# A change to a kernel

A Trainium2 kernel in raw Bass. Each change is traced through the code before it is run; then its result is given, and at the end why.

## The inputs

From the reference program:

~~~python
kernel_name = 'mk_seq_preln_d2_jaxref_r4_8d7461'
~~~

The reference program's inputs, by name, type and shape:

~~~text
L0_attn_X: float32 [8, 512, 256]
L0_attn_w_G: float32 [8, 4, 256]
L0_attn_b_G: float32 [8, 4]
L0_attn_w_K: float32 [8, 64, 256]
L0_attn_w_V: float32 [8, 64, 256]
L0_attn_w_Q: float32 [8, 64, 256]
L0_attn_w_O: float32 [512, 256]
L0_attn_init_K_rec: float32 [4, 32, 64]
L0_attn_init_V_rec: float32 [4, 32, 64]
L0_ffn_ln1_weight: float32 [256]
L0_ffn_ln1_bias: float32 [256]
L0_ffn_ln2_weight: float32 [256]
L0_ffn_ln2_bias: float32 [256]
L0_ffn_qkv_weight: float32 [384, 256]
L0_ffn_proj_weight: float32 [256, 256]
L0_ffn_router_weight: float32 [256, 8]
L0_ffn_moe_w1: float32 [8, 256, 512]
L0_ffn_moe_w2: float32 [8, 512, 256]
L1_attn_WQ: float32 [16, 16, 256]
L1_attn_WK: float32 [16, 16, 256]
L1_attn_WV: float32 [16, 16, 256]
L1_attn_WO: float32 [256, 256]
L1_attn_gamma: float32 [256]
L1_attn_beta: float32 [256]
L1_ffn_w_gate: int32 [768, 256]
L1_ffn_w_up: int32 [768, 256]
L1_ffn_w_down: int32 [256, 768]
~~~

## The kernel

This version passes the check below. Parts that the changes do not touch are left out, as marked.

~~~python
from contextlib import ExitStack
import numpy as np
import concourse.bass as bass
from concourse import mybir
F32 = mybir.dt.float32
BF16 = mybir.dt.bfloat16
I32 = mybir.dt.int32
U32 = mybir.dt.uint32
ALU = mybir.AluOpType
ACT = mybir.ActivationFunctionType
AX = mybir.AxisListType
P = 128
NB, T, D = 8, 512, 256
NT = NB * T // P
TS = T // P
KC = D // P
EPS = 1e-5
H0, E0, L0, DK = 8, 4, 32, 64
WIN = L0 + T
# ... lines 20 to 22 left out
NE, FE = 8, 512
CAP = 1280
SLOTS = NE * CAP
# ... lines 26 to 29 left out
def bc(ap, shape):
    return ap.broadcast_to(shape)
class Chain:
    def __init__(self, eng, sem, base=0):
        self.eng, self.sem, self.base, self.n = eng, sem, base, 0
    def step(self, ins):
        self.n += 1
        ins.then_inc(self.sem, 1)
        self.eng.wait_ge(self.sem, self.base + self.n)
    def mark(self, ins):
        self.n += 1
        ins.then_inc(self.sem, 1)
        return self.n
    def after(self, n):
        self.eng.wait_ge(self.sem, self.base + n)
def pass_gate(k, eng):
    eng.sem_inc(k.gates_passed, 1)
class Kernel:
    def __init__(self, nc, a, out):
        self.nc, self.a, self.out = nc, a, out
        self.n = 0
        self.finished, self.stage_sems, self.stage = [], [], None
    def sb(self, ctx, name, shape, dt=F32):
        return ctx.enter_context(self.nc.sbuf_tensor(name, shape, dt))
    def ps(self, ctx, name, shape, dt=F32):
        return ctx.enter_context(self.nc.psum_tensor(name, shape, dt))
    def sem(self, ctx, name):
        s = ctx.enter_context(self.nc.semaphore(name))
        if ctx is self.stage:
            self.stage_sems.append(s)
        return s
# ... lines 61 to 65 left out
def build(nc, a, out):
    k = Kernel(nc, a, out)
    with ExitStack() as ctx:
        k.X = k.sb(ctx, "X", [P, NT, D])
        k.BST = k.sb(ctx, "BST", [P, NT, 6])
        k.mean = k.sb(ctx, "mean", [P, NT])
        k.rstd = k.sb(ctx, "rstd", [P, NT])
        k.ident = k.sb(ctx, "ident", [P, P])
        k.ones = k.sb(ctx, "ones", [P, P])
        k.mhalf = k.sb(ctx, "mhalf", [P, NT])
        k.stored = k.sem(ctx, "out_stored")
        k.ln_steps, k.ln_var, k.ln_root = k.sem(ctx, "ln_steps"), k.sem(ctx, "ln_var"), k.sem(ctx, "ln_root")
        k.gates_passed = k.sem(ctx, "gates_passed")
        k.rows_dram = nc.dram_tensor("token_rows", (NB * T, D), F32, kind="Internal").ap()
        k.xT_dram = nc.dram_tensor("x_turned", (P, KC, NB * T), F32, kind="Internal").ap()
        k.y_dram = nc.dram_tensor("expert_out", (SLOTS + P, D), F32, kind="Internal").ap()
        with ExitStack() as c1:
            k.Rec = k.sb(c1, "Rec", [P, NB, WIN, E0])
# ... lines 84 to 91 left out
        with ExitStack() as c2:
# ... lines 93 to 96 left out
            k.LG = k.sb(c2, "LG", [P, NB, TS, NE])
# ... lines 98 to 103 left out
            experts(k)
            retention(k, w)
        swiglu(k)
class RecurrenceWeights:
    def __init__(self, k, ctx):
        self.wg = k.sb(ctx, "wg", [P, KC, H0 * E0])
# ... lines 110 to 115 stand in the diff
        a = self.a
        sp.dma_start(self.wg[:, :, :], a["wg"].rearrange("(k p) n -> p k n", p=P)).then_inc(self.loaded, 16)
# ... lines 118 to 123 stand in the diff
        self.wo = k.sb(ctx, "wo", [P, 4, D])
        self.window_mask = k.sb(ctx, "window_mask", [P, E0 * 2 * L0])
        NQ = T // L0
        self.QT = [k.sb(ctx, f"QT{r}", [P, 2, NQ, 4, L0]) for r in range(2)]
        self.XS = k.sb(ctx, "XS", [P, KC, T])
        self.loaded, self.sel_loaded = k.sem(ctx, "w_weights"), k.sem(ctx, "w_sel_loaded")
        self.x_ready = k.sem(ctx, "w_x_ready")
        self.a = k.a
        self.k = k
    def load(self, sp):
        a = self.a
        sp.dma_start(self.wq[:, :, :], a["wq"].rearrange("(k p) n -> p k n", p=P)).then_inc(self.loaded, 16)
        sp.dma_start(self.wo[:, :, :], a["wo"].rearrange("(k p) n -> p k n", p=P)).then_inc(self.loaded, 16)
        sp.dma_start(self.window_mask[DK:P, :], a["mask"]).then_inc(self.loaded, 16)
        for r in range(2):
            sp.dma_start(self.QT[r][DK:P, :, :, :, :].rearrange("p g b h t -> p (g b h t)"), a["sel"]).then_inc(self.sel_loaded, 16)
    def load_turned(self, sp):
        sp.dma_start(self.XS[:, :, :], self.k.xT_dram[:, :, 0:T]).then_inc(self.x_ready, 16)
def setup(k, following):
    nc, a = k.nc, k.a
    with ExitStack() as ctx:
# ... lines 145 to 151 left out
        def _(sp):
            for n in range(NB):
                sp.dma_start(k.X[:, n * TS:(n + 1) * TS, :],
                             a["x"][n * T:(n + 1) * T, :].rearrange("(i p) c -> p i c", p=P)
                             ).then_inc(parts[n // (NB // 2)], 16)
            sp.dma_start(k.ident[:, :], a["ident"]).then_inc(const, 16)
# ... lines 158 to 160 left out
        def _(pool):
            nc.gpsimd.memset(k.mhalf[:, :], -0.5).then_inc(ones_set, 1)
            nc.gpsimd.memset(k.ones[:, :], 1.0).then_inc(ones_set, 1)
        @block.vector
        def _(dve):
            for n in range(2):
                dve.wait_ge(parts[n], 64)
                for t in range(n * NT // 2, (n + 1) * NT // 2):
                    nc.vector.bn_stats(k.BST[:, t, :], k.X[:, t, :]).then_inc(stats, 1)
def stats_steps(nc, chain, bst, mean, var, tmp, ready):
    me, mo, ve, vo = bst[:, :, 1], bst[:, :, 4], bst[:, :, 2], bst[:, :, 5]
    m1 = chain.mark(nc.vector.tensor_tensor(mean, me, mo, ALU.add))
    m2 = chain.mark(nc.vector.tensor_tensor(tmp, me, mo, ALU.subtract))
# ... lines 174 to 180 left out
    nc.vector.tensor_scalar(var, var, 1.0 / D, EPS, ALU.mult, ALU.add).then_inc(ready, 1)
class RowStats:
    def __init__(self, k, ctx):
        self.k, self.n = k, k.n
        self.tmp = k.sb(ctx, f"ln{k.n}_tmp", [P, NT])
        self.var = k.sb(ctx, f"ln{k.n}_var", [P, NT])
        k.n += 1
    def sums(self, dve):
        k = self.k
        chain = Chain(dve, k.ln_steps, self.n * 6)
        stats_steps(k.nc, chain, k.BST[:, :, :], k.mean[:, :], self.var[:, :], self.tmp[:, :], k.ln_var)
        assert chain.n == 6
# ... lines 193 to 196 left out
            k.nc.gpsimd.tensor_tensor(k.rstd[:, r], self.var[:, r], k.mhalf[:, r], ALU.pow).then_inc(k.ln_root, 1)
    def ready(self, eng, part):
        eng.wait_ge(self.k.ln_root, self.n * 2 + part + 1)
def normalise(k, dst, tile):
    return k.nc.vector.tensor_scalar(dst, k.X[:, bass.ds(tile, 1), :], k.mean[:, bass.ds(tile, 1)],
                                     k.rstd[:, bass.ds(tile, 1)], ALU.subtract, ALU.mult)
# ... lines 203 to 236 stand in the diff
        init_set = k.sem(ctx, "r_init_set")
        zero = k.sb(ctx, "zero_rows", [P, D])
# ... lines 239 to 460 stand in the diff
    QB = 32
    NQ = T // QB
    KW = 2 * L0
    SP2 = 2 * NQ
    NV = (NQ + 1 + 3) // 4
    made_at = {1: ("Q", 0), 2: ("Q", 1), 4: ("V", 0), 5: ("Q", 2), 6: ("Q", 3), 7: ("V", 1), 8: ("V", 2),
# ... lines 467 to 469 left out
    assert MADE == 8 + NV
    LAST_V = order.index(("V", NV - 1))
    scale = 1.0 / 8.0
    with ExitStack() as ctx:
        k.open_stage(ctx)
        wq, wo, window_mask, weights = w.wq, w.wo, w.window_mask, w.loaded
# ... lines 476 to 478 left out
        V = [k.sb(ctx, f"V{r}", [P, NQ + 1, DK]) for r in range(2)]
        mx = k.sb(ctx, "mx", [P, 2, 2])
        nm = k.sb(ctx, "nm", [P, 2, 2])
        sums = k.sb(ctx, "sums", [P, 4, 2])
# ... lines 483 to 510 left out
        class At:
            def __init__(self, j, s, lag):
                w = s - lag
                self.g = j * SP2 + w
                self.r, self.q = (w % SP2) // NQ, w % NQ
                self.t = j * 2 + w // NQ
                self.following = not (isinstance(self.t, int) and self.t == NB - 1)
# ... lines 518 to 527 left out
        def _(pool):
# ... lines 529 to 532 left out
            def cover(t):
                rows = k.Rec[DK:P, bass.ds(t, 1), :, :].rearrange("p a t e -> p (a t e)")
# ... lines 535 to 551 left out
        def _(pe):
# ... lines 553 to 557 left out
            def make(t, n, bank=psB, banks=1):
                what, part = order[n]
                pe.wait_ge(b_evac, t * MADE + n + 1 - min(n, banks - 1))
                if what == "Q":
                    pe.wait_ge(x_ready, t * 16 + 16)
                    pair, half = part // 2, part % 2
# ... lines 564 to 652 left out
            def turned(b):
                act.wait_ge(o_ready, b.g + 1 + 2)
                act.wait_ge(z_ready, b.t * TS + b.q // 4 + 1)
                nc.scalar.copy(YT[:, :, b.q * QB:(b.q + 1) * QB],
                               psO[b.q % 2][:, 0:P].rearrange("p (h t) -> p h t", h=4)).then_inc(y_evac, 1)
            def step(j, s, late):
                if late >= 0:
                    b = At(j, s, 0)
                    exponentials(b)
                if b3 := lagging(j, s, late, 3):
                    turned(b3)
                if late >= 0 and b.q in made_at and b.following:
                    made(b.t + 1, 1 - b.r, order.index(made_at[b.q]))
# ... lines 666 to 678 left out
            def normed(b):
                dve.wait_ge(e_done, b.g * 2 + 2 + 4)
                nc.vector.reciprocal(rs[:, b.q % 2, :], sums[:, b.q % 4, :]).then_inc(rs_done, 1)
                dve.wait_ge(rs_done, b.g + 1)
                for hg in range(2):
                    ins = nc.vector.tensor_scalar(probs[:, b.q % 4, hg, :], probs[:, b.q % 4, hg, :],
                                                  rs[:, b.q % 2, hg:hg + 1], None, ALU.mult)
                ins.then_inc(n_done, 1)
            def turned(b):
                dve.wait_ge(p_ready, b.g + 1 + 4)
                dve.wait_ge(o_ready, b.g + 1)
                nc.vector.tensor_copy(PT[:, b.q % 2, :, :, :], psP[b.q % 2][:, :, :, :]).then_inc(p_evac, 1)
# ... lines 691 to 698 left out
            def step(j, s, late):
                if late >= 0:
                    maxima(At(j, s, 0))
                if b1 := lagging(j, s, late, 1):
                    normed(b1)
                if b2 := lagging(j, s, late, 2):
                    turned(b2)
                b6 = lagging(j, s, late, 6)
                if b6 and b6.q % 4 == 3:
                    add(b6)
# ... lines 709 to 717 left out
        tmp, rstd = k.sb(ctx, "p_tmp", [P, TS]), k.sb(ctx, "p_rstd", [P, TS])
        XN = k.sb(ctx, "p_XN", [P, TS, D])
        XT = k.sb(ctx, "p_XT", [P, KC, T])
        psT = [k.ps(ctx, f"p_psT{c}", [P, T]) for c in range(KC)]
        psQ = [k.ps(ctx, f"p_psQ{s}", [P, QKVW]) for s in range(4)]
        weights = k.sem(ctx, "p_weights")
        steps, var_ready, root = k.sem(ctx, "p_steps"), k.sem(ctx, "p_var_ready"), k.sem(ctx, "p_root")
        xn_ready, t_ready, t_evac = k.sem(ctx, "p_xn_ready"), k.sem(ctx, "p_t_ready"), k.sem(ctx, "p_t_evac")
        q_ready, q_evac = k.sem(ctx, "p_q_ready"), k.sem(ctx, "p_q_evac")
        rows = RowStats(k, ctx)
# ... lines 728 to 798 left out
    S = NB
    G = 4
# ... lines 801 to 820 left out
        AT = k.sb(ctx, "o_AT", [P, 2, KC, P])
        mean, var = k.sb(ctx, "o_mean", [P, S]), k.sb(ctx, "o_var", [P, S])
        tmp, rstd = k.sb(ctx, "o_tmp", [P, S]), k.sb(ctx, "o_rstd", [P, S])
        XN = k.sb(ctx, "o_XN", [P, 4, D])
        XT = k.sb(ctx, "o_XT", [P, 2, KC, P])
        psA = [k.ps(ctx, f"o_psA{s}", [P, KC, P]) for s in range(2)]
        psH = [k.ps(ctx, f"o_psH{s}", [P, D]) for s in range(2)]
        psT = [k.ps(ctx, f"o_psT{s}", [P, KC, P]) for s in range(2)]
        psL = k.ps(ctx, "o_psL", [P, S, NE])
        weights, steps = k.sem(ctx, "a_weights"), k.sem(ctx, "a_steps")
# ... lines 831 to 837 left out
        xn_ready, t_ready, t_evac = k.sem(ctx, "a_xn_ready"), k.sem(ctx, "a_t_ready"), k.sem(ctx, "a_t_evac")
# ... lines 839 to 922 left out
            def turned(j, s):
                pe.wait_ge(xn_ready, j * S + s + 1)
                pe.wait_ge(t_evac, (j * S + s) * KC + KC)
                for c in range(KC):
                    mm = pe.transpose(psT[s % 2][:, c, :], XN[:, s % 4, c * P:(c + 1) * P], k.ident[:, :])
                mm.then_inc(t_ready, 1)
# ... lines 929 to 1024 left out
            def normed(j, s):
                dve.wait_ge(t_ready, j * S + s + 1)
                dve.wait_ge(row_stored[s % 4], j * 32 + (s // 4 * 16 + 16))
                hs = k.HS[:, bass.ds(j + s * TS, 1), :].rearrange("p a c -> p (a c)")
                nc.vector.tensor_scalar(XN[:, s % 4, :], hs, mean[:, s:s + 1], rstd[:, s:s + 1],
                                        ALU.subtract, ALU.mult).then_inc(xn_ready, 1)
# ... lines 1031 to 1074 left out
def route(k, following):
    nc, a = k.nc, k.a
    NA = SLOTS // P
    G = 8
    NG = NT * 2 // G
    with ExitStack() as ctx:
        k.open_stage(ctx)
        before = k.sb(ctx, "before", [P, P])
# ... lines 1083 to 1096 left out
        place = k.sb(ctx, "place", [P, 2, NT, 2])
        row_of = k.sb(ctx, "row_of", [P, 2, G, P])
        tile_of = k.sb(ctx, "tile_of", [P, 2, G, NA])
        psR = k.ps(ctx, "o_psR", [P, NT, NE])
        psI = k.ps(ctx, "o_psI", [P, NA])
        weights, steps = k.sem(ctx, "o_weights"), k.sem(ctx, "o_steps")
# ... lines 1103 to 1203 left out
def experts(k):
    nc, a = k.nc, k.a
    CH = 2 * P
# ... lines 1207 to 1213 left out
        XT = k.sb(ctx, "e_XT", [P, 2, KC, CH])
# ... lines 1215 to 1339 left out
    def __init__(self, k, ctx):
        self.wqkv = k.sb(ctx, "n_wqkv", [P, KC, 3 * D])
        self.wo = k.sb(ctx, "n_wo", [P, KC, D])
        self.gam, self.bet = k.sb(ctx, "n_gam", [P, KC]), k.sb(ctx, "n_bet", [P, KC])
        self.rotC, self.rotS = k.sb(ctx, "rotC", [P, TS, 2 * D]), k.sb(ctx, "rotS", [P, TS, 2 * D])
        self.causal = k.sb(ctx, "causal", [P, P])
        self.carry = k.sb(ctx, "carry", [P, KC, P])
        self.group = k.sb(ctx, "group", [P, KC, H1])
        self.parity = k.sb(ctx, "parity", [P, 2])
        self.loaded = k.sem(ctx, "n_weights")
        self.a = k.a
# ... lines 1351 to 1365 left out
def retention(k, w):
    nc, a = k.nc, k.a
    with ExitStack() as ctx:
# ... lines 1369 to 1371 left out
        weights = w.loaded
        cidx = k.sb(ctx, "cidx", [P, 2, 2], U32)
        YG = k.sb(ctx, "YG", [P, 2, 2, D])
        bst = k.sb(ctx, "n_bst", [P, 2, 6])
        stat = k.sb(ctx, "n_stat", [P, 2, 2])
        std, rstd = k.sb(ctx, "n_std", [P, 2, 1]), k.sb(ctx, "n_rstd", [P, 2, 1])
        XN = k.sb(ctx, "n_XN", [P, 2, D])
        XT = k.sb(ctx, "n_XT", [P, 2, KC, P])
# ... lines 1380 to 1382 left out
        V = k.sb(ctx, "n_V", [P, 2, D])
        Vpar = [k.sb(ctx, f"Vpar{par}", [P, 2, D]) for par in range(2)]
        KT = k.sb(ctx, "n_KT", [P, 2, KC, P])
        QT = k.sb(ctx, "n_QT", [P, 2, KC, P])
# ... lines 1387 to 1395 left out
        spread = k.sb(ctx, "n_spread", [P, H1, DH])
        RN = k.sb(ctx, "n_RN", [P, KC, P])
        RT = k.sb(ctx, "n_RT", [P, KC, P])
# ... lines 1399 to 1404 left out
        psR, psNew = psRS[:, 0, :, :], psRS[:, 1, :, :]
        psInv, psVar = psR, psQK[:, 0:H1]
        zeroed = k.sem(ctx, "n_zeroed")
        xn_ready, xt_ready, xt_evac = k.sem(ctx, "n_xn_ready"), k.sem(ctx, "n_xt_ready"), k.sem(ctx, "n_xt_evac")
# ... lines 1409 to 1431 left out
            def peeled(g):
                step(g // TS, g % TS, lambda d: 0 <= g + d < NT)
# ... lines 1434 to 1440 left out
        class Chunk:
            def __init__(self, i, s, lag):
                w = s + lag
                self.g, self.i, self.s, self.x = i * TS + w, i + w // TS, w % TS, w % 2
                self.pair = i * (TS // 2) + w // 2
                self.states = self.i * (TS - 1) + self.s
                self.adds = self.i * (TS - 2) + max(self.s - 1, 0)
                self.ends = self.s == TS - 1
# ... lines 1449 to 1451 left out
        def _(pe):
# ... lines 1453 to 1492 left out
            def from_state(c):
                pe.wait_ge(st_done, c.g + 2)
                for h in range(KC):
                    pe.matmul(psR[:, h, :], state[:, h, :], QT[:, c.x, h, :], start=(h == 0), stop=False,
                              skip_group_check=True)
            def from_chunk(c):
                pe.wait_ge(s_masked, c.g * 4 + 4 + 4)
                pe.wait_ge(vpar_ready, c.g + 1)
                for h in range(KC):
                    for par in range(2):
                        for r in range(4):
                            n = (h * 4 + r) * 2
                            mm = pe.matmul(psR[32 * r:32 * r + 32, h, :], Vpar[par][:, c.x, n * DH:(n + 2) * DH],
                                           ST[:, r, h, par, :], start=False, stop=(r == 3 and h == 1 and par == 1),
                                           skip_group_check=True)
# ... lines 1508 to 1533 left out
            def step(i, s, has):
                new, one, two, three = Chunk(i, s, 0), Chunk(i, s, -1), Chunk(i, s, -2), Chunk(i, s, -3)
# ... lines 1536 to 1557 left out
        def _(act):
# ... lines 1559 to 1563 left out
            act.wait_ge(weights, 16 * 10)
            act.wait_ge(zeroed, 3)
            def deviation(c):
                act.wait_ge(stat_ready, c.g + 1)
                act.wait_ge(xn_ready, c.g + 1)
                nc.scalar.activation(std[:, c.x, :], stat[:, c.x, 1:2], ACT.Sqrt, bias=eps[:, 0:1]).then_inc(std_ready, 1)
            def x_turned(c):
                act.wait_ge(xt_ready, c.g + 1)
                nc.scalar.copy(XT[:, c.x, :, :], psX[:, :, :]).then_inc(xt_evac, 1)
            def values(c):
                act.wait_ge(v_ready, c.g + 1)
                nc.scalar.copy(V[:, c.x, :], psV[:, :]).then_inc(v_evac, 1)
            def values_parted(c):
                act.wait_ge(v_evac, c.g + 2)
                for par in range(2):
                    def side(x):
                        return x.rearrange("p (g h d) -> p g h d", h=2, d=DH)[:, :, par, :]
                    ins = nc.scalar.copy(side(Vpar[par][:, c.x, :]), side(V[:, c.x, :]))
                ins.then_inc(vpar_ready, 1)
            def result_read(c):
                act.wait_ge(r_ready, c.g + 1)
                act.wait_ge(rn_ready, c.g + 1)
                nc.scalar.copy(R[:, c.x, :, :], psR[:, :, :]).then_inc(r_read, 1)
# ... lines 1587 to 1589 left out
            def inverse_spread(c):
                act.wait_ge(inverse_done, c.g + 1)
                nc.scalar.copy(spread[:, :, :], bc(inv[:, :].unsqueeze(2), [P, H1, DH])).then_inc(inv_spread, 1)
            def scaled(c):
                act.wait_ge(rn_ready, c.g + 1 + 2)
                for h in range(KC):
                    ins = nc.scalar.activation(RT[:, h, :], RN[:, h, :], ACT.Identity, bias=bet[:, h:h + 1],
                                               scale=gam[:, h:h + 1])
                ins.then_inc(rt_ready, 1)
            def keys_turned(c):
                act.wait_ge(x_ready, c.g + 2)
                for par in range(2):
                    ins = nc.scalar.activation(KT[:, par, :, :], psK[:, 0, :, :], ACT.Copy, scale=parity[:, par:par + 1])
                ins.then_inc(x_evac, 1)
            def queries_turned(c):
                nc.scalar.copy(QT[:, c.x, :, :], psK[:, 1, :, :]).then_inc(x_evac, 1)
            def step(i, s, has):
                new, one, two, three = Chunk(i, s, 0), Chunk(i, s, -1), Chunk(i, s, -2), Chunk(i, s, -3)
                if has(-3):
                    scaled(three)
# ... lines 1610 to 1617 stand in the diff
                if has(1):
                    x_turned(Chunk(i, s, 1))
                if has(-2):
                    inverse_spread(two)
# ... lines 1622 to 1627 stand in the diff
            k.clear_finished()
            pool.sem_inc(rot_ready, 1)
            pool.sem_inc(rows_used, 2)
            for par in range(2):
                nc.gpsimd.memset(Vpar[par][:, :, :], 0.0).then_inc(zeroed, 1)
            nc.gpsimd.memset(eps[:, :], EPS).then_inc(zeroed, 1)
            pool.wait_ge(zeroed, 3)
            def row(t, g):
                return t[:, bass.ds(g, 1), :].rearrange("p a c -> p (a c)")
            def gathered(c):
# ... lines 1638 to 1641 left out
                for j in range(2):
                    pool.indirect_dma_start(YG[:, c.x, j, :], None, k.y_dram[:, :],
                                            bass.IndirectOffsetOnAxis(ap=cidx[:, c.x, j:j + 1], axis=0)).then_inc(got[c.x], 16)
            def squared(c):
                pool.wait_ge(r_read, c.g + 2)
                pool.wait_ge(m_ready, c.g) if not isinstance(c.g, int) or c.g else None
                x = R[:, c.x, :, :]
                nc.gpsimd.tensor_tensor(sq[:, :, :], x, x, ALU.mult).then_inc(sq_ready, 1)
# ... lines 1650 to 1654 left out
            def step(i, s, has):
                if has(3):
                    gathered(Chunk(i, s, 3))
                if has(0):
                    rotated(Chunk(i, s, 0))
                if has(-2):
                    squared(Chunk(i, s, -2))
            stream(pool, step)
        @block.vector
        def _(dve):
# ... lines 1665 to 1669 left out
            dve.sem_inc(xn_ready, 2)
            dve.sem_inc(z_added, 3)
            dve.wait_ge(weights, 16 * 10)
# ... lines 1673 to 1685 left out
            def arrived(c, j):
# ... lines 1687 to 1690 left out
                ins = nc.vector.scalar_tensor_tensor(row(k.X, c.g), YG[:, c.x, j, :], row(k.prob, c.g)[:, j:j + 1], row(k.X, c.g),
# ... lines 1692 to 1707 left out
            def rotate(c):
# ... lines 1709 to 1711 left out
                for x in range(2):
                    def lane(y, z):
                        return y.rearrange("p (n two) -> p n two", two=2)[:, :, z]
                    ins = nc.vector.tensor_tensor(lane(m2[:, :], x), lane(psQK[:, :], 1 - x), lane(rotS[:, c.s, :], x), ALU.mult)
# ... lines 1716 to 1748 left out
            def step(i, s, has):
                new, one, two, three = Chunk(i, s, 0), Chunk(i, s, -1), Chunk(i, s, -2), Chunk(i, s, -3)
# ... lines 1751 to 1775 left out
def swiglu(k):
    nc, a = k.nc, k.a
    M = FF // P
    with ExitStack() as ctx:
# ... lines 1780 to 1782 left out
        XN = k.sb(ctx, "f_XN", [P, TS, D])
        XT = k.sb(ctx, "f_XT", [P, KC, T])
        SG = k.sb(ctx, "f_SG", [P, 2, T])
        HT = k.sb(ctx, "f_HT", [P, M, T])
        psT = [k.ps(ctx, f"f_psT{c}", [P, T]) for c in range(KC)]
        psG = [k.ps(ctx, f"f_psG{s}", [P, T]) for s in range(2)]
# ... lines 1789 to 1791 left out
        xn_ready, t_ready, t_evac = k.sem(ctx, "f_xn_ready"), k.sem(ctx, "f_t_ready"), k.sem(ctx, "f_t_evac")
        g_ready, g_done, u_done = k.sem(ctx, "f_g_ready"), k.sem(ctx, "f_g_done"), k.sem(ctx, "f_u_done")
        y_ready, y_added = k.sem(ctx, "f_y_ready"), k.sem(ctx, "f_y_added")
        rows = RowStats(k, ctx)
# ... lines 1796 to 1836 left out
        def _(act):
            act.sem_inc(t_evac, 2)
            act.sem_inc(g_done, 2)
            def turned(i):
                act.wait_ge(t_ready, i + 2)
                for c in range(KC):
                    nc.scalar.copy(XT[:, c, :], psT[c][:, :]).then_inc(t_evac, 1)
            def gates(i):
                for m in range(M):
                    act.wait_ge(g_ready, (i * M + m) * 2 + 1)
                    act.wait_ge(u_done, i * M + m + 1)
                    nc.scalar.activation(SG[:, m % 2, :], psG[m % 2][:, :], ACT.Silu, scale=QSCALE).then_inc(g_done, 1)
# ... lines 1849 to 1861 left out
        def _(dve):
# ... lines 1863 to 1867 left out
            def normed(i):
                dve.wait_ge(t_ready, i + 1)
                for u in range(TS):
                    normalise(k, XN[:, u, :], i * TS + u).then_inc(xn_ready, 1)
            def hidden(i):
                for m in range(M):
                    dve.wait_ge(g_ready, (i * M + m) * 2 + 2)
                    dve.wait_ge(g_done, i * M + m + 1 + 2)
                    dve.wait_ge(y_ready, i * TS + TS)
                    nc.vector.scalar_tensor_tensor(HT[:, m, :], psU[m % 2][:, :], QSCALE, SG[:, m % 2, :],
                                                   ALU.mult, ALU.mult).then_inc(u_done, 1)
            def add(i):
                for u in range(TS):
                    dve.wait_ge(y_ready, i * TS + u + 1 + 4)
                    x = k.X[:, bass.ds(i * TS + u, 1), :].rearrange("p a c -> p (a c)")
                    nc.vector.scalar_tensor_tensor(x, psY[u % 2][:, :], QSCALE, x, ALU.mult, ALU.add).then_inc(y_added, 1)
# ... lines 1884 to 1897 left out
def lay_out(x):
# ... lines 1899 to 1908 left out
    q, s = np.arange(32)[:, None], np.arange(64)[None, :]
    at = np.concatenate([np.broadcast_to(s, (32, 64)), np.broadcast_to((s - L0) % 64, (32, 64))])
    q = np.concatenate([q, q])
    seen = (at > q) & (at <= q + L0)
    c["mask"] = f(np.repeat(np.where(seen, 0.0, NEG).astype(np.float32), E0, axis=1))
    sel = np.zeros((2, 32, 2, T // 64, 2, 4, 32), np.float32)
    for odd in range(2):
        sel[odd, :, :, :, odd, :, :] = np.eye(32, dtype=np.float32)[:, None, None, None, :]
    c["sel"] = f(sel.reshape(64, -1))
    col = lambda v: f(v.reshape(KC, P).T)
    c["qkv1"] = f(x["L0_ffn_qkv_weight"].T)
    c["proj"] = f(x["L0_ffn_proj_weight"].T)
    c["router"] = f(x["L0_ffn_router_weight"])
    c["ln1w"], c["ln1b"] = col(x["L0_ffn_ln1_weight"]), col(x["L0_ffn_ln1_bias"])
# ... lines 1923 to 1928 stand in the diff
    c["wqkv1"] = f(np.concatenate([flat(x["L1_attn_WQ"]), flat(x["L1_attn_WK"]), flat(x["L1_attn_WV"])]).T)
    c["wo1"] = f(x["L1_attn_WO"])
    c["gamma"], c["beta"] = col(x["L1_attn_gamma"]), col(x["L1_attn_beta"])
    c["rotC"], c["rotS"], c["carry"] = decay_tables()
    heads = np.arange(KC)[None, :, None] * (P // DH) + np.arange(P)[:, None, None] // DH
    c["group"] = np.where(heads == np.arange(H1)[None, None, :], 1.0 / DH, 0.0).astype(np.float32)
    c["parity"] = (np.arange(P)[:, None] // DH % 2 == np.arange(2)[None, :]).astype(np.float32)
    c["causal"] = np.triu(np.ones((P, P), np.float32))
    c["wgu"] = f(np.concatenate([x["L1_ffn_w_gate"], x["L1_ffn_w_up"]]).T)
    c["wd"] = f(x["L1_ffn_w_down"].T)
    return c
def decay_tables():
    freq = (10.0 ** (-4.0 * (np.arange(0, DH, 2, dtype=np.float32) / np.float32(DH)))).astype(np.float32)
    angle = (np.arange(T, dtype=np.float32)[:, None] * freq[None, :]).astype(np.float64)
# ... lines 1943 to 1945 left out
    def spread(t):
        t = t.reshape(TS, P, 1, 1, DH).transpose(1, 0, 2, 3, 4) * both[:, None, :, :, None]
        return np.ascontiguousarray(t.reshape(P, TS, 2 * D).astype(np.float32))
# ... lines 1949 to 1970 left out
~~~

## The check

Each version is built for the chip and then run in the instruction-level simulator with its race detector on. The run must end, and the outputs must be finite and agree with the reference within bounds. A version can fail by a data race, a semaphore race, a deadlock, NaN or inf, wrong values, a read of memory that it has not written, or a refusal by the build. The simulator fills memory that was never written with NaN and refuses most reads of bytes that still belong to an earlier tile.

## Change 1, to the kernel above

~~~diff
--- before.py
+++ after.py
@@ -110,6 +110,7 @@
         self.bg = k.sb(ctx, "bg", [1, H0 * E0])
         self.wkv = k.sb(ctx, "wkv", [P, KC, H0 * P])
         self.ikv = k.sb(ctx, "ikv", [P, E0, L0])
+        self.own = k.sb(ctx, "own", [P, P // H0])
         self.loaded = k.sem(ctx, "r_weights")
         self.a = k.a
     def load(self, sp):
@@ -118,6 +119,7 @@
         sp.dma_start(self.bg[:, :], a["bg"]).then_inc(self.loaded, 16)
         sp.dma_start(self.wkv[:, :, :], a["wkv"].rearrange("(k p) n -> p k n", p=P)).then_inc(self.loaded, 16)
         sp.dma_start(self.ikv[:, :, :], a["ikv"]).then_inc(self.loaded, 16)
+        sp.dma_start(self.own[:, :], a["own"]).then_inc(self.loaded, 16)
 class WindowWeights:
     def __init__(self, k, ctx):
         self.wq = k.sb(ctx, "wq", [P, KC, H0 * DK])
@@ -203,34 +205,33 @@
 def recurrence(k, w, following):
     nc, a = k.nc, k.a
     HE = H0 * E0
-    HH = H0 // 2
-    EV = E0 - 1
-    summed_pairs = [(h, e) for h in range(H0) for e in range(EV if h < HH else EV - 1)]
-    NV = len(summed_pairs)
+    ROW = P + E0
+    GT = P // H0
+    NG = P // GT
     with ExitStack() as ctx:
         k.open_stage(ctx)
-        wg, bg, wkv, ikv, weights = w.wg, w.bg, w.wkv, w.ikv, w.loaded
+        wg, bg, wkv, ikv, own, weights = w.wg, w.bg, w.wkv, w.ikv, w.own, w.loaded
         XN = k.sb(ctx, "XN1", [P, 2, D])
         XT = k.sb(ctx, "XT1", [P, TS, KC, P])
-        eg = k.sb(ctx, "eg", [P, TS, HE])
-        G = k.sb(ctx, "G", [P, TS, HE])
-        A = k.sb(ctx, "A", [P, TS, E0])
-        gated = k.sb(ctx, "gated", [P, 2, H0 + HH, P])
-        acc = k.sb(ctx, "acc", [P, 2, E0 + 1, P])
-        gT = k.sb(ctx, "gT", [P, E0, T])
-        AT = k.sb(ctx, "AT", [P, E0, T])
-        seed = k.sb(ctx, "seed", [P, E0, L0])
-        psT = k.ps(ctx, "psT", [P, KC, P])
-        psG = k.ps(ctx, "psG", [P, TS, HE])
-        psKV = [[k.ps(ctx, f"psKV{s}{h}", [P, 4, P]) for h in range(2)] for s in range(2)]
-        psR = k.ps(ctx, "psR", [P, E0, P])
+        eg = k.sb(ctx, "eg", [P, 2, HE])
+        A = k.sb(ctx, "A", [P, 2, E0])
+        KV = k.sb(ctx, "KV", [P, 2, H0, ROW])
+        KD = k.sb(ctx, "KD", [P, 2, NG, ROW])
+        GB = k.sb(ctx, "GB", [P, 2, NG, E0, GT])
+        AT = k.sb(ctx, "AT", [P, 2, E0, P])
+        seed = k.sb(ctx, "seed", [P, 2, E0, NG])
+        psT = k.ps(ctx, "psT", [P, 2, KC, P])[:, 0, :, :]
+        psG = k.ps(ctx, "psG", [P, 4 * P])[:, 0:HE]
+        psKV = [k.ps(ctx, f"psKV{h}", [P, 4, P]) for h in range(2)]
+        psC = [k.ps(ctx, f"psC{x}", [P, E0, P]) for x in range(2)]
         psA = k.ps(ctx, "psA", [P, E0, P])
         xn_ready, t_ready, t_evac = k.sem(ctx, "r_xn_ready"), k.sem(ctx, "r_t_ready"), k.sem(ctx, "r_t_evac")
         g_ready, g_exp, g_gate = k.sem(ctx, "r_g_ready"), k.sem(ctx, "r_g_exp"), k.sem(ctx, "r_g_gate")
-        kv_ready, acc_step = k.sem(ctx, "r_kv_ready"), k.sem(ctx, "r_acc_step")
-        gated_ready, gated_step, gated_summed = k.sem(ctx, "r_gated"), k.sem(ctx, "r_gated_step"), k.sem(ctx, "r_gated_summed")
-        ra_ready, ra_evac = k.sem(ctx, "r_ra_ready"), k.sem(ctx, "r_ra_evac")
-        scan_done = k.sem(ctx, "r_scan_done")
+        kv_ready, kv_evac = k.sem(ctx, "r_kv_ready"), k.sem(ctx, "r_kv_evac")
+        dealt = [k.sem(ctx, f"r_dealt{x}") for x in range(2)]
+        gb_made, c_ready = k.sem(ctx, "r_gb_made"), k.sem(ctx, "r_c_ready")
+        a_made, a_ready, at_evac = k.sem(ctx, "r_a_made"), k.sem(ctx, "r_a_ready"), k.sem(ctx, "r_at_evac")
+        seeded, opened, scan_done = k.sem(ctx, "r_seeded"), k.sem(ctx, "r_opened"), k.sem(ctx, "r_scan_done")
         rows = RowStats(k, ctx)
         xt_stored = [k.sem(ctx, f"r_xt_stored{u}") for u in range(TS)]
         gate_step, scan_step = k.sem(ctx, "r_gate_step"), k.sem(ctx, "r_scan_step")
@@ -239,222 +240,203 @@
         zero_set, zero_stored = k.sem(ctx, "zero_set"), k.sem(ctx, "zero_stored")
         block = ctx.enter_context(nc.Block())
         def stream(eng, step):
-            def peeled(g):
-                step(g // TS, g % TS, lambda d: 0 <= g + d < NT)
-            for g in range(-TS, TS):
-                peeled(g)
+            def peeled(t):
+                step(t // TS, t % TS, lambda d: 0 <= t + d < NT)
+            for t in range(-2, TS):
+                peeled(t)
             with eng.Fori(1, NB - 1) as i:
-                for u in range(TS):
-                    step(i, u, lambda d: True)
-            for g in range(NT - TS, NT + 1):
-                peeled(g)
+                for s in range(TS):
+                    step(i, s, lambda d: True)
+            for t in range(NT - TS, NT + 2):
+                peeled(t)
+        class Tile:
+            def __init__(self, i, s, lag):
+                w = s + lag
+                self.t, self.i, self.u, self.x = i * TS + w, i + w // TS, w % TS, w % 2
+                self.pair = i * (TS // 2) + w // 2
+        def firsts(x):
+            return x.rearrange("p e (l c) -> p e l c", c=GT)[:, :, :, 0]
         @block.sync
         def _(sp):
             following.load(sp)
             for u in range(TS):
                 sp.sem_inc(xt_stored[u], 16)
-            sp.wait_ge(zero_set, 1)
-            sp.dma_start(k.y_dram[SLOTS:SLOTS + P, :], zero[:, :]).then_inc(zero_stored, 16)
-            with sp.Fori(0, NB) as i:
-                for u in range(TS):
-                    sp.wait_ge(t_evac, i * TS + u + 2)
-                    sp.dma_start(k.xT_dram[:, :, bass.ds(i * T + u * P, P)], XT[:, u, :, :]).then_inc(xt_stored[u], 16)
+            def stored(c):
+                sp.wait_ge(t_evac, c.t + 1)
+                sp.dma_start(k.xT_dram[:, :, bass.ds(c.i * T + c.u * P, P)], XT[:, c.u, :, :]).then_inc(xt_stored[c.u], 16)
+            def deal(c):
+                sp.wait_ge(kv_evac, c.t * 2 + 2 + 2)
+                sp.wait_ge(g_gate, c.t + 1 + 1)
+                sp.wait_ge(c_ready, c.t + 1)
+                for g in range(NG):
+                    sp.dma_start(KD[:, c.x, g, :], KV[g * GT:(g + 1) * GT, c.x, :, :]).then_inc(dealt[c.x], 16)
+            def step(i, s, has):
+                if has(1):
+                    stored(Tile(i, s, 1))
+                if has(0):
+                    deal(Tile(i, s, 0))
+            for t in range(-1, NT):
+                step(t // TS, t % TS, lambda d: t + d < NT and t + d >= 0)
             for u in range(TS):
                 sp.wait_ge(xt_stored[u], 16 * (NB + 1))
             following.load_turned(sp)
+            sp.wait_ge(zero_set, 1)
+            sp.dma_start(k.y_dram[SLOTS:SLOTS + P, :], zero[:, :]).then_inc(zero_stored, 16)
             sp.wait_ge(zero_stored, 16)
         @block.gpsimd
         def _(pool):
             k.clear_finished()
-            pool.sem_inc(gated_summed, 2)
             rows.roots(pool)
             nc.gpsimd.memset(zero[:, :], 0.0).then_inc(zero_set, 1)
-            pool.wait_ge(weights, 64)
+            pool.wait_ge(weights, 80)
+            pool.wait_ge(zero_set, 1)
             for n in range(NB):
                 nc.gpsimd.tensor_copy(k.Rec[:, n, 0:L0, :].rearrange("p t e -> p e t"), ikv[:, :, :]).then_inc(init_set, 1)
-            def head_sum(t, v):
-                ch = Chain(pool, gated_step, t * 2)
-                x = gated[:, v % 2, :, :]
-                pool.wait_ge(gated_ready, t * 2 + 2 + 8)
-                ch.step(nc.gpsimd.tensor_tensor(x[:, HH:H0, :], x[:, HH:H0, :], x[:, 0:HH, :], ALU.add))
-                two = x[:, HH:, :].rearrange("p (e h) c -> p e h c", e=2)
-                ch.step(nc.gpsimd.tensor_tensor(two[:, :, 0:2, :], two[:, :, 0:2, :], two[:, :, 2:4, :], ALU.add))
-                pool.wait_ge(ra_ready, t * 2 + 5)
-                nc.gpsimd.tensor_tensor(acc[:, v % 2, EV:, :], two[:, :, 0, :], two[:, :, 1, :], ALU.add).then_inc(gated_summed, 1)
-            def step(i, u, has):
+            def spread(c):
+                pool.wait_ge(dealt[c.x], c.pair * (16 * NG) + 16 * NG)
+                pool.wait_ge(c_ready, c.t + 1)
+                nc.gpsimd.tensor_tensor(GB[:, c.x, :, :, :], bc(own[:, :].unsqueeze(1).unsqueeze(1), [P, NG, E0, GT]),
+                                        bc(KD[:, c.x, :, P:].unsqueeze(3), [P, NG, E0, GT]), ALU.mult).then_inc(gb_made, 1)
+            def opened_at(c):
+                pool.wait_ge(at_evac, c.t + 1 + 1)
+                pool.wait_ge(scan_done, c.t + 1)
+                nc.gpsimd.tensor_tensor(seed[:, c.x, :, :], firsts(AT[:, c.x, :, :]), ikv[:, :, c.u * NG:(c.u + 1) * NG],
+                                        ALU.mult).then_inc(seeded, 1)
+                pool.wait_ge(seeded, c.t + 1)
+                nc.gpsimd.tensor_copy(firsts(AT[:, c.x, :, :]),
+                                      zero[:, 0:E0 * NG].rearrange("p (e l) -> p e l", e=E0)).then_inc(opened, 1)
+            def step(i, s, has):
+                if has(-1):
+                    spread(Tile(i, s, -1))
                 if has(0):
-                    head_sum(i * TS + u, u)
+                    opened_at(Tile(i, s, 0))
             stream(pool, step)
         @block.tensor
         def _(pe):
-            pe.sem_inc(t_ready, 2)
-            pe.sem_inc(kv_ready, 4)
-            pe.sem_inc(ra_ready, 8)
-            pe.wait_ge(weights, 64)
-            def turned(t, v):
-                pe.wait_ge(t_evac, t + 1)
-                pe.wait_ge(xn_ready, t + 1)
-                for c in range(KC):
-                    mm = pe.transpose(psT[:, c, :], XN[:, v % 2, c * P:(c + 1) * P], k.ident[:, :])
+            pe.sem_inc(c_ready, 2)
+            pe.wait_ge(weights, 80)
+            def turned(c):
+                pe.wait_ge(xn_ready, c.t + 1)
+                pe.wait_ge(t_evac, c.t)
+                for h in range(KC):
+                    mm = pe.transpose(psT[:, h, :], XN[:, c.x, h * P:(h + 1) * P], k.ident[:, :])
                 mm.then_inc(t_ready, 1)
-            def gates(t, v):
-                pe.wait_ge(t_evac, t + 2)
-                pe.wait_ge(g_exp, t + 1)
-                for c in range(KC):
-                    pe.matmul(psG[:, v, :], XT[:, v, c, :], wg[:, c, :], start=(c == 0), stop=False)
-                pe.matmul(psG[:, v, :], k.ones[0:1, :], bg[0:1, :], start=False, stop=True).then_inc(g_ready, 1)
-            def keys_values(t, v):
-                pe.wait_ge(t_evac, t + 2)
-                pe.wait_ge(acc_step, t * NV + NV)
-                pe.wait_ge(gated_ready, t * 2 + 6)
+            def gates(c):
+                pe.wait_ge(t_evac, c.t + 1)
+                pe.wait_ge(g_exp, c.t + 1)
+                for h in range(KC):
+                    pe.matmul(psG, XT[:, c.u, h, :], wg[:, h, :], start=(h == 0), stop=False)
+                pe.matmul(psG, k.ones[0:1, :], bg[0:1, :], start=False, stop=True).then_inc(g_ready, 1)
+            def keys_values(c):
+                pe.wait_ge(t_evac, c.t + 1)
                 for half in range(2):
-                    for c in range(KC):
-                        mm = pe.matmul(psKV[v % 2][half][:, :, :], XT[:, v, c, :],
-                                       wkv[:, c, half * 512:(half + 1) * 512], start=(c == 0), stop=(c == KC - 1))
-                mm.then_inc(kv_ready, 1)
-            def sums_turned(t, v):
-                pe.wait_ge(acc_step, t * NV + 3 * NV)
-                pe.wait_ge(gated_summed, t + 3)
-                pe.wait_ge(ra_evac, t * 2 + 1)
-                for e in (0, 1, 3):
-                    pe.transpose(psR[:, e, :], acc[:, v % 2, e, :], k.ident[:, :])
-                pe.matmul(psR[:, EV - 1, :], acc[:, v % 2, EV - 1, :], k.ident[:, :], start=True, stop=False)
-                pe.matmul(psR[:, EV - 1, :], acc[:, v % 2, E0, :], k.ident[:, :], start=False, stop=True).then_inc(ra_ready, 1)
-                pe.wait_ge(ra_evac, t * 2 + 2)
+                    pe.wait_ge(kv_evac, c.t * 2 + half + 1)
+                    for h in range(KC):
+                        mm = pe.matmul(psKV[half][:, :, :], XT[:, c.u, h, :], wkv[:, h, half * 512:(half + 1) * 512],
+                                       start=(h == 0), stop=(h == KC - 1))
+                    mm.then_inc(kv_ready, 1)
+            def sums(c):
+                pe.wait_ge(gb_made, c.t + 1)
+                pe.wait_ge(scan_done, c.t + 1)
+                for g in range(NG):
+                    mm = pe.matmul(psC[c.x][:, :, g * GT:(g + 1) * GT], KD[:, c.x, g, 0:P],
+                                   GB[:, c.x, g, :, :].rearrange("p e t -> p (e t)"), start=(g == 0), stop=(g == NG - 1),
+                                   skip_group_check=True)
+                mm.then_inc(c_ready, 1)
+            def decays_turned(c):
+                pe.wait_ge(a_made, c.t + 1)
+                pe.wait_ge(at_evac, c.t + 1)
                 for e in range(E0):
-                    mm = pe.transpose(psA[:, e, :], bc(A[:, v, e:e + 1], [P, P]), k.ident[:, :])
-                mm.then_inc(ra_ready, 1)
-            def step(i, u, has):
-                g = i * TS + u
-                if has(3):
-                    turned(g + 3, (u + 3) % TS)
-                if has(2):
-                    gates(g + 2, (u + 2) % TS)
+                    mm = pe.transpose(psA[:, e, :], bc(A[:, c.x, e:e + 1], [P, P]), k.ident[:, :])
+                mm.then_inc(a_ready, 1)
+            def step(i, s, has):
+                if has(0):
+                    keys_values(Tile(i, s, 0))
                 if has(1):
-                    keys_values(g + 1, (u + 1) % TS)
-                if has(-1):
-                    sums_turned(g - 1, (u - 1) % TS)
+                    turned(Tile(i, s, 1))
+                if has(-2):
+                    sums(Tile(i, s, -2))
+                if has(1):
+                    gates(Tile(i, s, 1))
+                if has(0):
+                    decays_turned(Tile(i, s, 0))
             stream(pe, step)
         @block.scalar
         def _(act):
-            act.sem_inc(t_evac, 1)
             act.sem_inc(g_exp, 1)
-            act.sem_inc(gated_ready, 8)
-            act.sem_inc(ra_evac, 2)
-            def turned(t, v, i):
-                act.wait_ge(t_ready, t + 3)
-                act.wait_ge(kv_ready, t + 1)
-                act.wait_ge(xt_stored[v], i * 16 + 16)
-                nc.scalar.copy(XT[:, v, :, :], psT[:, :, :]).then_inc(t_evac, 1)
-            def exponential(t, v):
-                act.wait_ge(g_ready, t + 1)
-                act.wait_ge(g_gate, t + 1)
-                nc.scalar.activation(eg[:, v, :], psG[:, v, :], ACT.Exp, scale=-1.0).then_inc(g_exp, 1)
-            def gate(t, v, half):
-                if half == 1:
-                    act.wait_ge(kv_ready, t + 1 + 4)
-                    act.wait_ge(g_gate, t + 1 + 4)
-                    act.wait_ge(gated_summed, t + 1)
-                else:
-                    act.wait_ge(acc_step, t * NV + (HH * EV + 2 * NV))
-                for h in range(4 * half, 4 * half + 4):
-                    for e in (EV, EV - 1)[:1 + half]:
-                        place = h if e == EV else h + HH
-                        ins = nc.scalar.activation(gated[:, v % 2, place, :], psKV[v % 2][half][:, h % 4, :], ACT.Copy,
-                                                   scale=G[:, v, h * E0 + e:h * E0 + e + 1])
-                ins.then_inc(gated_ready, 1)
-            def sums_turned(t, v, i):
-                if v == 0:
-                    act.wait_ge(scan_done, i + 1)
-                act.wait_ge(ra_ready, t * 2 + 1 + 8)
-                nc.scalar.copy(gT[:, :, v * P:(v + 1) * P], psR[:, :, :]).then_inc(ra_evac, 1)
-                act.wait_ge(ra_ready, t * 2 + 2 + 8)
-                nc.scalar.copy(AT[:, :, v * P:(v + 1) * P], psA[:, :, :]).then_inc(ra_evac, 1)
-            def step(i, u, has):
-                g = i * TS + u
+            act.sem_inc(kv_evac, 2)
+            act.sem_inc(at_evac, 1)
+            def kept(c, half):
+                if half == 0 and not (isinstance(c.t, int) and c.t < 2):
+                    act.wait_ge(dealt[c.x], c.pair * (16 * NG))
+                act.wait_ge(kv_ready, c.t * 2 + half + 1)
+                nc.scalar.copy(KV[:, c.x, half * 4:half * 4 + 4, 0:P], psKV[half][:, :, :]).then_inc(kv_evac, 1)
+            def turned(c):
+                act.wait_ge(t_ready, c.t + 1)
+                act.wait_ge(xt_stored[c.u], c.i * 16 + 16)
+                nc.scalar.copy(XT[:, c.u, :, :], psT).then_inc(t_evac, 1)
+            def exponential(c):
+                act.wait_ge(g_ready, c.t + 1)
+                act.wait_ge(g_gate, c.t)
+                nc.scalar.activation(eg[:, c.x, :], psG, ACT.Exp, scale=-1.0).then_inc(g_exp, 1)
+            def decays(c):
+                act.wait_ge(a_ready, c.t + 1)
+                act.wait_ge(scan_done, c.t + 1)
+                nc.scalar.activation(AT[:, c.x, :, :], psA[:, :, :], ACT.Relu).then_inc(at_evac, 1)
+            def step(i, s, has):
                 if has(0):
-                    gate(g, u, 1)
-                if has(3):
-                    turned(g + 3, (u + 3) % TS, i + (u + 3) // TS)
-                if has(2):
-                    exponential(g + 2, (u + 2) % TS)
-                if has(-1):
-                    sums_turned(g - 1, (u - 1) % TS, i)
+                    kept(Tile(i, s, 0), 0)
+                    kept(Tile(i, s, 0), 1)
+                if has(1):
+                    turned(Tile(i, s, 1))
+                    exponential(Tile(i, s, 1))
                 if has(0):
-                    gate(g, u, 0)
+                    decays(Tile(i, s, 0))
             stream(act, step)
         @block.vector
         def _(dve):
-            dve.sem_inc(g_gate, 4)
-            dve.sem_inc(acc_step, 2 * NV)
-            dve.sem_inc(scan_done, 1)
+            dve.sem_inc(g_gate, 1)
+            dve.sem_inc(scan_done, 2)
             rows.sums(dve)
             rows.ready(dve, 0)
-            dve.wait_ge(weights, 64)
-            def normed(t, v):
-                dve.wait_ge(t_ready, t + 1)
-                normalise(k, XN[:, v % 2, :], t).then_inc(xn_ready, 1)
-            GATE_PARTS = 5
-            def gates(t, v, part):
-                if part > 0:
-                    dve.wait_ge(gate_step, t * 4 + part)
-                if part == 0:
-                    dve.wait_ge(g_exp, t + 2)
-                    dve.wait_ge(gated_ready, t * 2 + 2)
-                    nc.vector.tensor_scalar(G[:, v, :], eg[:, v, :], 1.0, None, ALU.add).then_inc(gate_step, 1)
-                elif part == 1:
-                    nc.vector.reciprocal(G[:, v, :], G[:, v, :]).then_inc(gate_step, 1)
-                elif part == 2:
-                    dve.wait_ge(ra_ready, t * 2 + 2)
-                    nc.vector.tensor_reduce(A[:, v, :], G[:, v, :].rearrange("p (h e) -> p e h", e=E0), AX.X,
-                                            ALU.add).then_inc(gate_step, 1)
-                elif part == 3:
-                    nc.vector.tensor_scalar(A[:, v, :], A[:, v, :], 1.0, -1.0, ALU.min, ALU.mult).then_inc(gate_step, 1)
-                else:
-                    nc.vector.tensor_scalar(A[:, v, :], A[:, v, :], 1.0, None, ALU.add).then_inc(g_gate, 1)
-            def head_sum(t, v, gates_after):
-                dve.wait_ge(kv_ready, t + 1 + 4)
-                dve.wait_ge(g_gate, t + 1 + 4)
-                dve.wait_ge(ra_ready, t * 2 + 5)
-                for n, (h, e) in enumerate(summed_pairs):
-                    if (h, e) == (HH, 0):
-                        dve.wait_ge(gated_ready, t * 2 + 1 + 8)
-                    g = G[:, v, h * E0 + e:h * E0 + e + 1]
-                    kv = psKV[v % 2][h // 4][:, h % 4, :]
-                    if h == 0:
-                        ins = nc.vector.tensor_scalar(acc[:, v % 2, e, :], kv, g, None, ALU.mult)
-                    else:
-                        dve.wait_ge(acc_step, t * NV + (summed_pairs.index((h - 1, e)) + 1 + 2 * NV))
-                        ins = nc.vector.scalar_tensor_tensor(acc[:, v % 2, e, :], kv, g, acc[:, v % 2, e, :],
-                                                             ALU.mult, ALU.add)
-                    ins.then_inc(acc_step, 1)
-                    if gates_after and n % 4 == 3:
-                        gates(t + 1, (v + 1) % TS, n // 4)
-            def scan(i):
-                ch = Chain(dve, scan_step, i * 3)
-                dve.wait_ge(ra_evac, i * 2 * TS + 2 * TS + 2)
-                gs = gT[:, :, :].rearrange("p e (l c) -> p e l c", c=T // L0)[:, :, :, 0]
-                As = AT[:, :, :].rearrange("p e (l c) -> p e l c", c=T // L0)[:, :, :, 0]
-                ch.step(nc.vector.tensor_tensor(seed[:, :, :], As, ikv[:, :, :], ALU.mult))
-                ch.step(nc.vector.tensor_tensor(gs, gs, seed[:, :, :], ALU.add))
-                ch.step(nc.vector.memset(As, 0.0))
+            dve.wait_ge(weights, 80)
+            def normed(c):
+                if isinstance(c.t, int) and c.t == NT // 2:
+                    rows.ready(dve, 1)
+                if not (isinstance(c.t, int) and c.t < 2):
+                    dve.wait_ge(t_ready, c.t - 1)
+                normalise(k, XN[:, c.x, :], c.t).then_inc(xn_ready, 1)
+            def gates(c):
+                gate = KV[:, c.x, :, P:]
+                dve.wait_ge(g_exp, c.t + 1 + 1)
+                nc.vector.tensor_scalar(eg[:, c.x, :], eg[:, c.x, :], 1.0, None, ALU.add).then_inc(gate_step, 1)
+                if not (isinstance(c.t, int) and c.t < 2):
+                    dve.wait_ge(dealt[c.x], c.pair * (16 * NG))
+                dve.wait_ge(gate_step, c.t * 3 + 1)
+                nc.vector.reciprocal(gate, eg[:, c.x, :].rearrange("p (h e) -> p h e", e=E0)).then_inc(g_gate, 1)
+                dve.wait_ge(g_gate, c.t + 1 + 1)
+                dve.wait_ge(a_ready, c.t) if not (isinstance(c.t, int) and c.t == 0) else None
+                nc.vector.tensor_reduce(A[:, c.x, :], gate.rearrange("p h e -> p e h"), AX.X, ALU.add).then_inc(gate_step, 1)
+                dve.wait_ge(gate_step, c.t * 3 + 2)
+                nc.vector.tensor_scalar(A[:, c.x, :], A[:, c.x, :], -1.0, 1.0, ALU.mult, ALU.add).then_inc(a_made, 1)
+                dve.sem_inc(gate_step, 1)
+            def scan(c):
+                dve.wait_ge(c_ready, c.t + 1 + 2)
+                dve.wait_ge(opened, c.t + 1)
+                nc.vector.tensor_tensor(firsts(psC[c.x][:, :, :]), firsts(psC[c.x][:, :, :]), seed[:, c.x, :, :],
+                                        ALU.add).then_inc(scan_step, 1)
+                dve.wait_ge(scan_step, c.t + 1)
                 for e in range(E0):
-                    n = nc.vector.tensor_tensor_scan(k.Rec[:, bass.ds(i, 1), L0:WIN, e].rearrange("p a t -> p (a t)"),
-                                                     AT[:, e, :], gT[:, e, :], 0.0, ALU.mult, ALU.add)
-                n.then_inc(scan_done, 1)
-            def step(i, u, has):
-                g = i * TS + u
-                if isinstance(g, int) and g == 0:
-                    rows.ready(dve, 1)
-                if has(4):
-                    normed(g + 4, u)
+                    out = k.Rec[:, bass.ds(c.i, 1), L0 + c.u * P:L0 + (c.u + 1) * P, e].rearrange("p a t -> p (a t)")
+                    scan = nc.vector.tensor_tensor_scan(out, AT[:, c.x, e, :], psC[c.x][:, e, :], 0.0, ALU.mult, ALU.add)
+                scan.then_inc(scan_done, 1)
+            def step(i, s, has):
                 if has(0):
-                    head_sum(g, u, has(1))
-                elif has(1):
-                    for part in range(GATE_PARTS):
-                        gates(g + 1, (u + 1) % TS, part)
-                if u == 0 and has(-1):
-                    scan(i - 1)
+                    gates(Tile(i, s, 0))
+                if has(2):
+                    normed(Tile(i, s, 2))
+                if has(-2):
+                    scan(Tile(i, s, -2))
             stream(dve, step)
 def window_attention(k, w):
     nc, a = k.nc, k.a
@@ -1610,8 +1592,6 @@
                 if has(-1):
                     queries_turned(one)
                     values_parted(one)
-                if has(2):
-                    deviation(Chunk(i, s, 2))
                 if has(-2):
                     result_read(two)
                     root_of(two)
@@ -1622,6 +1602,8 @@
                 if has(0):
                     keys_turned(new)
                     values(new)
+                if has(2):
+                    deviation(Chunk(i, s, 2))
             stream(act, step)
         @block.gpsimd
         def _(pool):
@@ -1923,6 +1905,7 @@
     c["ln2w"], c["ln2b"] = col(x["L0_ffn_ln2_weight"]), col(x["L0_ffn_ln2_bias"])
     c["w1"], c["w2"] = f(x["L0_ffn_moe_w1"]), f(x["L0_ffn_moe_w2"])
     c["before"] = np.triu(np.ones((P, P), np.float32), 1)
+    c["own"] = f(np.kron(np.eye(P // H0, dtype=np.float32), np.ones((H0, 1), np.float32)))
     c["iota"] = f(np.tile(np.arange(P, dtype=np.float32), (P, 1)))
     c["token"] = f(np.arange(NB * T, dtype=np.float32).reshape(NT, P).T)
     flat = lambda w: w.reshape(D, D)
~~~

### Trace

1. Hunks in order.
 - RecurrenceWeights: `own` [128,16] and a fifth load on `loaded` (64 becomes 80).
 - Recurrence buffers: `gated`, `acc`, `gT`, `G` go. `KV` and `KD` [P,2,8,132], `GB` [P,2,8,4,16], smaller `AT`, `seed`, `eg`, `A` arrive. PSUM: `psT` 1 bank, `psG` 1, `psKV` 2, `psC` 2, `psA` 1.
 - Semaphores: `kv_evac`, `dealt[2]`, `gb_made`, `c_ready`, `a_made`, `a_ready`, `at_evac`, `seeded`, `opened`.
 - The five engine programs are rewritten with `Tile`; the zero-row store moves to the end of sync.
 - Retention, scalar step: `deviation` moves from before `result_read` to after `values`.
 - lay_out: `c["own"]`.

2. Space. Old scratch per partition: `gated` 12288, `acc` 5120, `gT` 8192, `AT` 8192, the rest about 1.6 KB. New: 8448 + 8448 + 4096 + 4096 and under 1 KB. It shrinks. PSUM is 7 banks of 8. Every matmul output stays within one bank: [P,4,128] fp32 is 2 KiB.

3. Loop bounds. Peeled t runs -2..3, the Fori covers 4..27, then 28..33. At t=-2, `Tile(-1,2,2)` gives w=4, t=0, i=0, u=0, pair=0. At t=33, `has(-2)` gives tile 31. In the Fori, offsets -2..2 give tiles 2..29, so `has` = True is right. `w//2` and `w%2` hold for negative w since TS is even.

4. Arithmetic of the deal. `KD[:, c.x, g, :]` from `KV[g*GT:(g+1)*GT, c.x, :, :]`: 16×8×132 elements into 128×132, so partition = token*8 + head. `own` = kron(eye16, ones(8,1)) is 1 where partition//8 equals the column. So GB holds G[token,head,e] only at its own token, and `KD[...,0:P]` as stationary sums over heads: psC[d,e,token], what the old acc transpose gave. The source and destination shapes differ while the counts agree. Would the builder refuse that? The printed code shows no rule; the destination steps partitions in dim 0 only, which satisfies the Trainium skill's DMA partition rule (DMA page). A small doubt remains.

5. psC accumulation. `start=(g == 0)` clears the bits of the whole bank, and the seven others write disjoint columns whose bits are clear, so they overwrite. This is the first idiom of the Trainium skill's PSUM page. The vector add into psC changes no bits; the next tile of that parity starts again with g=0.

6. Gates by hand. g_gate starts at 1. `exponential(t)` waits g_gate >= t, so gates through t-2 are done and eg[t%2] is free. `gates(t)` waits g_exp >= t+2, which is exp(t) with the initial 1. gate_step gains 3 per tile: scalar, reduce, sem_inc; waits 3t+1 and 3t+2 fit, and the sem_inc follows the second wait. A is 1 - sum, then Relu on the scalar engine, equal to 1 - min(sum,1). `A[c.x]` is rewritten after a_ready >= t. The only zero-valued waits (`t_evac`, `g_gate` at tile 0) are met at once.

7. KV and KD reuse. dealt[x] rises 128 per tile. For tile t of pair p, `kept` and `gates` wait p*128, which is tile t-2's eight DMAs complete; tiles 0 and 1 skip it. Could tile t's own DMAs fill the count early? `deal(t)` waits kv_evac >= 2t+4 and g_gate >= t+2, so both halves and the gate columns come first. `deal` also waits c_ready >= t+1, sums through t-2 done, so KD is free. `spread` waits the full 128(p+1), and the next deal of that parity cannot start until sums(t). Full counts are waited, as DMA completion needs.

8. XT, XN and psKV. `turned` on the scalar queue writes XT[u] after `kept(t-1)` saw kv_ready 2t and `exponential(t-1)` saw g_ready t, so PE's reads of tile t-4 are over; the store's read is covered by xt_stored. XN waits t_ready >= t-1. psKV waits kv_evac >= 2t+half+1, counting kept(t-1,half) with initial 2. psT waits t_evac >= t. These agree.

9. AT, seed, psC, psA. `decays(t)` waits scan_done >= t+1; with initial 2 that is scans through t-2. `opened_at` waits at_evac >= t+2 and the same scans, writes seed, waits `seeded`, then zeroes AT's firsts from `zero` (zero_set waited). `scan` waits c_ready >= t+3 and opened >= t+1, adds, waits scan_step, then scans. The firsts fall every 16 tokens, so tile u takes ikv columns 8u..8u+7, and the initial 0.0 suits, since each tile's first A is 0. psA waits at_evac >= t+1. Operands: one PSUM tensor input for each vector instruction; gpsimd touches only SBUF.

10. Deadlock, middle t=10. PE kv(10) needs kept(9). sums(8) needs spread(8), in pool step 9 after opened_at(8), needing decays(8) and scan(6): all earlier steps. decays_turned(10) needs gates(10), whose exp(10) is in scalar step 9. decays(10) needs scan(8), the end of vector step 10, which needs sums(8), already ahead of decays_turned(10) on PE. kept(11) follows and nothing above needs it. Sync deal(10) follows stored(11), whose evacuation comes before decays(10) on the scalar queue. No cycle. Tail: t=32 gives spread(31), t=33 gives sums(31), scan(31).

11. Missing wait? `if isinstance(c.t, int) and c.t == NT // 2: rows.ready(dve, 1)`: tile 16 is normed at t=14, inside the Fori, where c.t is not an int. So the wait is never emitted and tiles 16..31 read the second half of `rstd` with no direct wait. Is there an indirect order? By t=14 vector has run scan(11), which waited `opened`, raised by gpsimd instructions issued after `rows.roots(pool)`. Each Q7 core works through its instructions in order, and an instruction completes when all eight are done (GPSIMD page), so a later completion carries the earlier roots. The order stands through `opened`, provided the detector counts it the same way.

12. The zero store waits zero_set and is waited to 16 before sync ends. load_turned follows all xt_stored[u] >= 144 = 16 + 8*16. `own` is loaded before any use: gpsimd waits weights 80.

13. Retention. Could `deviation` placed after `keys_turned(new)` close a cycle? keys_turned waits x_ready, behind vector's rotate(new); a cycle through that wait needs vector to consume std_ready of tile +2 before that rotate. The vector step order is left out. x_turned(+1) in the same step uses the previous step's deviation, so the printed lines show no cycle.

14. Weighing. All printed counts, slots and waits agree. Remaining doubts are the unequal DMA shapes, the vector order in retention, and the dead `rows.ready(dve, 1)`. The riskiest new access is that rstd read, closed by `dve.wait_ge(opened, c.t + 1)` in earlier scans. The forecast is a pass.

Verdict before the run: it passes the check (chance of passing: 69 in 100).

### Result

The version failed with a data race.

~~~text
RaceCondition: Single-core race (core 0)
READ(rstd) without proper synchronization with prior op WRITE(rstd) which is Pool instruction #9, but this READ is only synchronized with Pool instructions through #8.
Prior Instruction I-566 :  PL TensorTensor out=[dt.float32@rstd_set+4:[[32, 128], [1, 28]]] in=[dt.float32@ln0_var_set+4:[[32, 128], [1, 28]], dt.float32@mhalf_set+4:[[32, 128], [1, 28]]] op=AluOpType.pow  update:S[ln_root]++1
Current Instruction I-1431 : DVE TensorScalarPtr wait:S[r_t_ready]>=3 out=[dt.float32@XN1_set:[[512, 128], [1, 256]]] in=[dt.float32@X_set+1024:[[8192, 128], [1, 256]], dt.float32@mean_set+4:[[32, 128], [1, 1]], dt.float32@rstd_set+4:[[32, 128], [1, 1]]] op0=AluOpType.subtract reverse0=False op1=AluOpType.mult reverse1=False apply_transpose=False is_tensor_scalar_addr=False is_scalar_tensor_tensor=False is_tensor_tensor_scan=False negate_second_output=False  update:S[r_xn_ready]++1
~~~

## Trying a fix

Step 11 saw that `rows.ready(dve, 1)` is never emitted, but placed its first use at tile 16 and trusted `opened`. The write covers `rstd` columns 4..31: `rstd_set+4`, count 28. The read takes column 4, and `X_set+1024` is 4*256, so it is `normed` of tile 4, with `r_t_ready>=3` its `c.t - 1`. That happens in peeled step t=2, before any `scan`: `scan` of tile 0 runs later in that step, since `has(2)` precedes `has(-2)`. `opened` therefore orders nothing here. The old code waited at g == 0, just before `normed(g + 4, u)`. The new condition `c.t == NT // 2` set the fault off. A repair has to wait for part 1 before tile 4, where the second part starts; `c.t == TS` does so, with `c.t` still an int.

~~~diff
--- before.py
+++ after.py
@@ -402,5 +402,5 @@
             dve.wait_ge(weights, 80)
             def normed(c):
-                if isinstance(c.t, int) and c.t == NT // 2:
+                if isinstance(c.t, int) and c.t == TS:
                     rows.ready(dve, 1)
                 if not (isinstance(c.t, int) and c.t < 2):
~~~

At t=2 the vector engine now waits `ln_root` for part 1 before it reads column 4, and every later tile follows on the same engine. `rows.roots(pool)` is issued before gpsimd waits on anything of this stage's tiles, so no cycle arises, and no count or buffer changes. The risk is a fault hidden behind this early one, chiefly the moved `deviation` in retention, whose vector order is left out. The other printed counts agree, so a pass is likely. Chance of passing: 80 in 100.

The patched version passed the check.

The run confirms that the wait at tile 4 closes the race and that the check finds no second fault, in the moved `deviation` or elsewhere; the patched version was not run on a chip. The patch cures the fault: it restores a wait that the kernel had at this tile, adds no other order and keeps the whole change. The printed lines show no other place to mend.

## Why change 1 failed

The rule comes from the message: a read needs an order after the write of the same bytes. In the passing kernel `if isinstance(g, int) and g == 0:` put `rows.ready(dve, 1)` on the same queue just before `normed(g + 4, u)`, so every later read of the second part stood behind it.

A chip is exposed too: the Trainium skill's architecture overview says engines run in parallel and unsynced access to the same memory is a real hazard. The failing version was not run on a chip.

The trace in hindsight. Step 11 went wrong. It saw that `rows.ready(dve, 1)` is never emitted, but wrote "tiles 16..31 read the second half of `rstd`", taking the split from the new test `NT // 2`. The range `r` in the root lines is left out, yet the removed lines showed where the wait was needed: at `g == 0`, directly before tile 4.

The stand-in order through `opened` was then tested only at t=14, not at the first read it had to cover. The other waits reached by t=2 give no order after Pool's second root: `t_ready` for tile 2 comes before PE's `sums(0)`, the first PE wait on `gb_made`, and `dealt` for tile 0 follows a `deal` whose `c_ready` wait the initial 2 meets.

Step 14 is false where it says that all printed waits agree and that `opened` in earlier scans closes the `rstd` read: no `scan` has run when tile 4 is normed. The recounted buffer sizes and `dealt` counts of steps 2 and 7 hold.

To carry over. When a rewrite moves a wait under a new constant and a Python `isinstance` test, compare the tile it guarded before with the tile it guards now, and check that it is emitted at all. An indirect order offered in its place must be tested at the first guarded read, not in mid-stream.
